# A change to a kernel

A Trainium2 kernel in raw Bass. Each change is traced through the code before it is run; then its result is given, and at the end why.

## The inputs

The reference program's inputs, by name, type and shape:

~~~text
x: float32 [8, 112, 256]
ctx_1024: float32 [8, 375, 256]
mask_1xSxS2_ik0: int32 [1, 112, 375]
mask_BxSxS2_ik1: int32 [8, 112, 375]
g_xattn: float32 [4]
g_ffn: float32 [4]
L0_xattn_qkv_w: float32 [768, 256]
L0_xattn_qkv_b: float32 [768]
L0_xattn_sa_out_w: float32 [256, 256]
L0_xattn_sa_out_b: float32 [256]
L0_xattn_in_proj_w: float32 [768, 256]
L0_xattn_in_proj_b: float32 [768]
L0_xattn_mha_out_w: float32 [256, 256]
L0_xattn_mha_out_b: float32 [256]
L0_xattn_lin1_w: float32 [1024, 256]
L0_xattn_lin1_b: float32 [1024]
L0_xattn_lin2_w: float32 [256, 1024]
L0_xattn_lin2_b: float32 [256]
L0_xattn_ln1_g: float32 [256]
L0_xattn_ln1_b: float32 [256]
L0_xattn_ln2_g: float32 [256]
L0_xattn_ln2_b: float32 [256]
L0_xattn_ln3_g: float32 [256]
L0_xattn_ln3_b: float32 [256]
L0_ffn_W_r: float32 [256, 256]
L0_ffn_W_k: float32 [256, 256]
L0_ffn_W_v: float32 [256, 256]
L0_ffn_mu_r: float32 [256]
L0_ffn_mu_k: float32 [256]
L1_xattn_Wq: float32 [256, 128]
L1_xattn_bq: float32 [128]
L1_xattn_Wk: float32 [256, 128]
L1_xattn_bk: float32 [128]
L1_xattn_Wv: float32 [256, 128]
L1_xattn_bv: float32 [128]
L1_xattn_Wo: float32 [128, 256]
L1_xattn_bo: float32 [256]
L1_ffn_gate_w: float32 [16, 256]
L1_ffn_Wg: float32 [16, 512, 256]
L1_ffn_Wu: float32 [16, 512, 256]
L1_ffn_Wd: float32 [16, 256, 512]
L1_ffn_Ws_g: float32 [512, 256]
L1_ffn_Ws_u: float32 [512, 256]
L1_ffn_Ws_d: float32 [256, 512]
L2_xattn_Wq: float32 [256, 256]
L2_xattn_bq: float32 [256]
L2_xattn_Wk: float32 [256, 256]
L2_xattn_bk: float32 [256]
L2_xattn_Wv: float32 [256, 256]
L2_xattn_bv: float32 [256]
L2_xattn_Wo: float32 [256, 256]
L2_xattn_bo: float32 [256]
L2_ffn_ln1_w: float32 [2, 256]
L2_ffn_ln1_b: float32 [2, 256]
L2_ffn_ln2_w: float32 [2, 256]
L2_ffn_ln2_b: float32 [2, 256]
L2_ffn_wq: float32 [2, 256, 256]
L2_ffn_wk: float32 [2, 256, 256]
L2_ffn_wv: float32 [2, 256, 256]
L2_ffn_wo: float32 [2, 256, 256]
L2_ffn_bq: float32 [2, 256]
L2_ffn_bk: float32 [2, 256]
L2_ffn_bv: float32 [2, 256]
L2_ffn_bo: float32 [2, 256]
L2_ffn_gate_w: float32 [2, 256, 8]
L2_ffn_gate_b: float32 [2, 8]
L2_ffn_e_w1: float32 [2, 8, 256, 1024]
L2_ffn_e_b1: float32 [2, 8, 1024]
L2_ffn_e_w2: float32 [2, 8, 1024, 256]
L2_ffn_e_b2: float32 [2, 8, 256]
L3_xattn_w_q: float32 [256, 1024]
L3_xattn_w_k: float32 [256, 1024]
L3_xattn_w_v: float32 [256, 1024]
L3_xattn_w_o: float32 [1024, 256]
L3_ffn_w_gate: float32 [1024, 256]
L3_ffn_w_up: float32 [1024, 256]
L3_ffn_w_down: float32 [256, 1024]
~~~

## The kernel

This version passes the check below. Parts that the changes do not touch are left out, as marked.

~~~python
from contextlib import ExitStack
import numpy as np
import concourse.bass as bass
from concourse import mybir
F32 = mybir.dt.float32
BF16 = mybir.dt.bfloat16
I32 = mybir.dt.int32
U32 = mybir.dt.uint32
ALU = mybir.AluOpType
ACT = mybir.ActivationFunctionType
AX_X = mybir.AxisListType.X
B, T, C = 8, 112, 256
# ... lines 13 to 15 left out
LANES = 4
ITERS = B // LANES
# ... lines 18 to 21 left out
KEY_TILES, KEY_W = 3, S2 // 3
# ... lines 23 to 41 left out
class Signal:
    def __init__(self, sem, base, times, lanes):
        self.sem, self.base, self.times, self.lanes = sem, base, times, lanes
    def at(self, it, r=0, j=0):
        return self.sem, it * (self.times * self.lanes) + (self.base + r * self.lanes + j + 1)
# ... lines 47 to 56 left out
        sem, base = known[name]
# ... lines 58 to 61 left out
    def __init__(self, tiles, heads, d, keys, key_tiles, wq, wk, wv, bq=None, bk=None, bv=None,
                 mask=None, guard=False, masked=None, by_parity=None, q_rows=None, turned=None):
        self.tiles, self.heads, self.d, self.keys, self.key_tiles = tiles, heads, d, keys, key_tiles
# ... lines 65 to 85 left out
def flamingo(nc, A, out):
    ctx = ExitStack()
    with ctx:
# ... lines 89 to 99 left out
        X = sb("x_state", [T, B, C])
# ... lines 101 to 114 left out
        x_mean = sb("x_mean", [T, B])
# ... lines 116 to 138 left out
        tiny = sb("tiny", [T, 20, LANES])
# ... lines 140 to 144 left out
        stream = sb("stream", [P, 8192])
        LB = 4864
        arena = sb("arena", [P, LANES * LB])
        at = {"n": 0}
# ... lines 149 to 181 left out
        xn, xa, y, xT, cT, qT, kT, V, E, PT, spread, wide, ga, accs, split, E_odd = ([] for _ in range(16))
        off = {}
        for j in range(LANES):
# ... lines 185 to 187 left out
            xn.append(cut(arena, 256)[0:T, :])
            off["n"] = at["n"] - 256 - j * LB
            E_odd.append(arena[:, j * LB + off["n"] + T:j * LB + off["n"] + T + S2])
            y.append(cut(arena, 256)[0:T, :])
            xT.append(three(cut(arena, 2 * T), 2))
            off["q"] = at["n"] - j * LB
# ... lines 194 to 196 left out
            off["e"] = at["n"] - j * LB
            E.append(cut(arena, 4 * T))
            off["p"] = at["n"] - j * LB
            PT.append(cut(arena, 4 * T))
            ga.append(arena[0:T, j * LB + off["e"]:j * LB + off["e"] + 512])
            off["s"] = at["n"] - j * LB
            spread.append(cut(arena, P)[0:T, :])
            at["n"] += at["n"] % 2
            off["c"] = at["n"] - j * LB
            cT.append(three(cut(arena, 2 * S2), 2))
            off["w"] = at["n"] - j * LB
            wide.append(cut(arena, 1024))
            accs.append(three(arena[0:T, j * LB + off["w"] + 256:j * LB + off["w"] + 256 + 2 * C], 2))
            assert at["n"] <= (j + 1) * LB, at["n"] - j * LB
        assert 2 * 2 * 4 * T <= off["e"] * 1
        maskb = [w[0:T, 512:512 + S2] for w in wide]
        OT = [three(w[:, 0:8 * T], 8) for w in wide]
        lanes = arena[:, :].rearrange("p (j w) -> p j w", j=LANES)
        PT_all = lanes[:, :, off["p"]:off["p"] + 4 * T]
        PT_odd = [lanes[:, :, off["w"] + 2 * T:off["w"] + 5 * T],
                  stream[:, 24 * P:24 * P + LANES * 3 * T].rearrange("p (j w) -> p j w", j=LANES)]
# ... lines 218 to 223 stand in the diff
            return lanes[:, 2 * h:2 * h + 2, start:start + n]
        qx = [a[:, 0:128].bitcast(BF16) for a in xa]
        xqT = [three(a[:, 0, :].bitcast(BF16), 2) for a in xT]
        hq = [a[0:T, :, :].rearrange("p k s -> p (k s)")[:, 0:512].bitcast(BF16) for a in cT]
        hqT = [three(stream[:, j * 4 * T:(j + 1) * 4 * T].bitcast(BF16), 8) for j in range(LANES)]
        n = 16 * T
        h_rows = [[w[0:T, :] for w in wide], [stream[0:T, n + j * FF:n + (j + 1) * FF] for j in range(LANES)]]
        n += LANES * FF
        x_rows = [[stream[0:T, n + j * 2 * C:n + j * 2 * C + C] for j in range(LANES)], xn]
        x_steps = [[stream[0:T, n + j * 2 * C + C:n + (j + 1) * 2 * C] for j in range(LANES)], y]
        assert n + LANES * 2 * C <= 8192
        assert off["w"] + 1024 + 20 * LANES <= LB
        tinies = [tiny, three(arena[0:T, off["w"] + 1024:off["w"] + 1024 + 20 * LANES], 20)]
        gate_bank, up_bank, turn_bank, down_bank = [bank[5], bank[0], bank[2]], [bank[6], bank[1], bank[3]], bank_bf[4], bank[7]
        gate_rows = [[arena[0:E2, j * LB + at_:j * LB + at_ + T] for j in range(LANES)]
                     for at_ in (off["s"], off["c"] + 520)]
        gate_rows_all = [lanes[0:E2, :, at_:at_ + T] for at_ in (off["s"], off["c"] + 520)]
        acc_pairs = [[lanes[0:T, 2 * h:2 * h + 2, off["w"] + 256 + it * C:off["w"] + 256 + (it + 1) * C]
                      for h in range(2)] for it in range(ITERS)]
        h2w = [three(arena[:, j * LB + off["c"]:j * LB + off["c"] + 2 * KC * T], 2) for j in range(LANES)]
        n = off["c"] + 72
# ... lines 245 to 248 left out
        before = arena[0:T, LB + n:LB + n + T]
# ... lines 250 to 255 left out
        assert n + P + 15 + E2 <= 3 * LB + off["w"]
# ... lines 257 to 267 left out
        tok_got = stream[0:T, 4096:8192].rearrange("t (i j k c) -> t i j k c", i=ITERS, j=LANES, k=TOP2)
# ... lines 269 to 274 left out
        def row(name, n=T):
            return rows[0:n, ROWS.index(name), :]
        def row2(l, name, n=T):
            return rows[0:n, l * len(ROWS2) + ROWS2.index(name), :]
        NORM_A, NORM_B, NORM_A2, NORM_B2 = range(4)
        def f_norms(l):
            return (0, 2, 4, 5) if l == 0 else (0, 1, 2, 3)
        def norm_counts(n, of_x=1):
            m = n - of_x
            return dict(stats_done=m, var_ready=m, veps_ready=2 * m, rstd_ready=2 * m, normed=n)
        def attn_counts(a):
            m, g = a.tiles, a.tiles * a.steps
            return dict(kq_out=m, v_out=m, k_ready=0 if a.whole_pairs else m, q_ready=m, v_ready=m, scores=g,
                        v_split=m if a.paired else 0, rowmin_ready=g, probs=g, probs_turned=g, probs_T=g, probs_rest_T=g, probs_used=g,
                        rinv_ready=m * (2 if a.guard else 1), rinv_spread=m, rinv_out=m, rinv_T=m, o_T=m)
# ... lines 290 to 299 left out
        a0 = Attention(2, 4, 32, S2, KEY_TILES, w_q0, w_k0, w_v0, "l0_bq", "l0_bk", row("l0_bv", KEY_W),
                       mask=no_mask, masked=twice, turned=turned_wide)
        a1 = Attention(1, 1, 128, S2, KEY_TILES, w_q1, w_k1, w_v1, "l1_bq", "l1_bk", row("l1_bv", KEY_W),
                       mask=lambda j: maskb[0], guard=True, masked=twice, turned=turned_wide)
        a2 = Attention(2, 8, 16, S2, KEY_TILES, w_q2, w_k2, w_v2, "l2_bq", "l2_bk", row("l2_bv", KEY_W),
                       mask=lambda j: maskb[j], masked=twice, turned=turned_stream,
                       by_parity=V_keys, q_rows=parity_q)
        af = [Attention(2, 8, 16, T, 1, w_f[l][0], w_f[l][1], w_f[l][2], f"f{l}_bq", f"f{l}_bk",
                        row2(l, "bv"), mask=lambda j: causal[:, :],
# ... lines 309 to 312 left out
        use = {k: n * ITERS for n, k in enumerate(("l0x", "l0f", "l1x", "rt", "l2x", "f0", "l3x", "l3f"))}
        s_xst, s_xvar, s_xveps, s_xrstd = (make(n) for n in ("x_summed", "x_var_ready", "x_veps_ready", "x_rstd_ready"))
        p_x = phase(1, x_added=1)
        p_l0x = phase(ITERS, one + ("rows_made",), **norm_counts(4), turned=3, xT_ready=3, proj_out=3, residual=2, rows_made=3, summed=1,
                      x_shifted=1, x_added=1, hid=1, hid_a=1, hid_b=1, **attn_counts(a0))
        p_l0f = phase(ITERS, one + ("mixed_prev", "mixed"), **norm_counts(1), turned=1, mixed_prev=2, mixed=2, rk=1, k_relu=1, k_sq=1, sig=1, proj_out=1, gated=1, x_added=1)
        p_l1x = phase(ITERS, one, **norm_counts(1), turned=1, xT_ready=1, proj_out=1, x_added=1,
                      **attn_counts(a1))
        p_rt = phase(ITERS, one, **norm_counts(1), turned=1, xT_ready=1, xT_spread=1, logits=1, lmax=1,
                     lexp=1, linv=1, scored=1)
        two = dict(lanes=2)
        p_ex = phase(E1 // EX_SLOTS, gu_out=1, e_gelu=1, e_hid=1, e_out=1, e_kept=1, lanes=EX_SLOTS)
        p_sh = phase(B // 2, gu_out=1, e_gelu=1, e_hid=1, e_out=1, added=1, **two)
        p_l2x = phase(ITERS, one, **norm_counts(1), turned=1, xT_ready=1, proj_out=1, x_added=1,
                      mask_ready=1, **attn_counts(a2))
        p_f, p_m = [], []
# ... lines 329 to 334 left out
        p_m.append(phase(MAX_TURNS, lanes=1, tok_turned=TOK_SLOTS, tok_xT=TOK_SLOTS, tok_h_out=2 * TOK_SLOTS,
                         tok_gelu=2 * TOK_SLOTS, tok_y_out=TOK_SLOTS, tok_y_kept=TOK_SLOTS))
        p_m.append(phase(ITERS, lanes=1, gu_out=2 * SEQ_ITEMS, e_gelu=2 * SEQ_ITEMS,
                         e_out=SEQ_ITEMS, added=SEQ_ITEMS))
# ... lines 339 to 370 left out
        def x_stats(v, u, group, ready=None):
            for j in range(LANES):
                if ready is not None:
                    wait_first(v, *ready(j))
                v.bn_stats(x_sums[:, j, :], x_at(group, j)).then_inc(s_xst, 1)
            for j in range(LANES):
                wait_first(v, s_xst, u * LANES + (j + 1))
                v.bn_aggr(x_mv[:, j, :], x_sums[:, j, :]).then_inc(s_xvar, 1)
            turn_of = bass.ds(group * LANES, LANES)
            wait_first(v, s_xvar, u * LANES + LANES)
            v.tensor_copy(x_mean[:, turn_of], x_mv[:, :, 0])
            v.tensor_scalar(x_veps[:, turn_of], x_mv[:, :, 1], EPS, None, ALU.add).then_inc(s_xveps, 1)
# ... lines 383 to 386 left out
        def x_norm(v, k, p, it, dst):
            wait_first(v, s_xrstd, it + (use[k] + 1))
            for j in range(LANES):
                b = it * LANES + j
                v.tensor_scalar(dst(j), x_at(it, j), x_mean[:, bass.ds(b, 1)], x_rstd[:, bass.ds(b, 1)],
                                ALU.subtract, ALU.mult).then_inc(p["normed"].sem, 1)
        def x_stats_ahead(v, k, p, it):
            x_stats(v, it + (use[k] + 1), (ITERS - 1) - it, lambda j: p["x_added"].at(it - 1, 0, j))
        def norm_stats(v, p, it, r, src, ready=None):
            for h in range(2):
                for j in range(2 * h, 2 * h + 2):
                    if ready is not None:
# ... lines 399 to 410 left out
        def norm_apply(v, p, it, r, src, dst):
            for j in range(LANES):
                if j % 2 == 0:
                    v.wait_ge(*p["rstd_ready"].at(it, 2 * r + j // 2))
                v.tensor_scalar(dst(j), src(j), mv[:, j, 0:1], rstd[:, j:j + 1], ALU.subtract,
                                ALU.mult).then_inc(p["normed"].sem, 1)
# ... lines 417 to 419 left out
        def turn(pe, p, it, r, rn, src, idle=0, free=None):
            keep_busy(pe, bank_t[3], idle)
            for j in range(LANES):
                if free is not None:
                    pe.wait_ge(*free(j))
                pe.wait_ge(*p["normed"].at(it, rn, j))
                for c in range(KC):
                    last = pe.transpose(bank_t[j][:, c * T:(c + 1) * T], src[j][:, c * P:(c + 1) * P],
                                        ident[0:T, 0:T])
                last.then_inc(p["turned"].sem, 1)
# ... lines 430 to 453 left out
            return last
        Q_AT = 384
# ... lines 456 to 465 stand in the diff
                else:
                    pe.wait_ge(*p["rowmin_ready"].at(it, m * a.steps - 1, j))
                k = keys_of(j)
# ... lines 469 to 471 left out
            def values_of(m, j):
# ... lines 473 to 475 left out
                k = keys_of(j)
# ... lines 477 to 512 left out
            def outputs_of(r):
                m, s = r // a.steps, r % a.steps
                if s == 0:
                    if m:
                        pe.wait_ge(*p["o_T"].at(it, m - 1))
# ... lines 518 to 521 left out
                for first in range(0, LANES, a.strips):
                    for i in range(n):
                        for j in range(first, min(first + a.strips, LANES)):
# ... lines 525 to 545 left out
            for m in range(a.tiles):
                for s in range(a.steps):
# ... lines 548 to 556 left out
                    more = m + 1 < a.tiles
                    if more:
# ... lines 559 to 563 left out
                    if more:
                        keys_queries(m + 1, 2)
                        keys_queries(m + 1, 3)
                    if not more and onto is not None:
# ... lines 568 to 583 left out
        def attend_vector(v, a, p, it, between=None):
# ... lines 585 to 640 left out
            def scale_heads(m):
                v.wait_ge(*p["probs_used"].at(it, (m + 1) * a.steps - 1))
                v.wait_ge(*p["rinv_T"].at(it, m))
                v.tensor_tensor(OT_all[:, :, m * T:(m + 1) * T], three(outs[:, 0:LANES * T], LANES), inv_all,
                                ALU.mult).then_inc(p["o_T"].sem, 1)
# ... lines 646 to 651 left out
            for m in range(a.tiles):
                for s in range(a.steps):
# ... lines 654 to 661 left out
                    more = m + 1 < a.tiles
# ... lines 663 to 677 left out
        def attend_scalar(act, a, p, it):
# ... lines 679 to 709 left out
                act.copy(inv_all, three(turned_inv[:, 0:LANES * T], LANES)).then_inc(p["rinv_T"].sem, 1)
            for j in range(LANES):
                keep_k(0, j)
            for m in range(a.tiles):
# ... lines 714 to 723 left out
                more = m + 1 < a.tiles
# ... lines 725 to 732 left out
        def attend_gpsimd(g, a, p, it, between=None):
# ... lines 734 to 749 left out
        def add_on(pe, j, row_of, residual=False, more=None):
            pe.matmul(bank_s[j][0:T, 0:C], ident[0:T, 0:T], row_of, start=True, stop=False)
            if residual:
                for c in range(KC):
                    pe.matmul(bank_s[j][0:T, c * P:(c + 1) * P], xT[j][:, c, :], ident[:, :], start=False, stop=False)
            if more is not None:
                pe.matmul(bank_s[j][0:T, 0:C], ident[0:T, 0:T], more, start=False, stop=False)
        def project_out(pe, p, it, r, w, ready, onto=False, stop=True):
# ... lines 758 to 766 left out
        def add_gated(v, p, it, src, gate, ready):
            for j in range(LANES):
                v.wait_ge(*ready(j))
                v.scalar_tensor_tensor(x_at(it, j), src(j), gates[0:T, gate:gate + 1], x_at(it, j), ALU.mult,
                                       ALU.add).then_inc(p["x_added"].sem, 1)
        at["n"] = 0
        xn_all = cut(arena, B * C)[0:T, :].rearrange("t (b c) -> t b c", b=B)
# ... lines 774 to 806 left out
        end = {k: (v.sem, v.base + n) for k, (v, n) in {
# ... lines 808 to 813 left out
        def _(sp):
# ... lines 815 to 862 left out
            sp.wait_ge(*end["l0x"])
# ... lines 864 to 868 left out
            sp.wait_ge(*end["l1x"])
# ... lines 870 to 886 left out
            sp.wait_ge(*end["sh"])
            for it in range(ITERS):
                for j in range(LANES):
                    context("l2", it, j, p_l2x["v_out"].at(0, a2.tiles - 1, j) if it else None)
                    if it:
                        sp.wait_ge(*p_l2x["rowmin_ready"].at(0, a2.tiles * a2.steps - 1, j))
                    load(maskb[j].bitcast(I32), A["mask2"][it * LANES + j], s_maskl[j])
            sp.wait_ge(*end["l2x"])
# ... lines 895 to 914 left out
            for r in range(1, TOK_SLOTS):
                if r == 2:
                    sp.wait_ge(*end["f0"])
# ... lines 918 to 927 left out
            for it in range(ITERS):
                sp.wait_ge(*p_f[1]["ids_ready"].at(it))
                for r in range(SEQ_ITEMS):
# ... lines 931 to 933 left out
                    if n == 2:
                        sp.wait_ge(*p_f[1]["g_out"].at(ITERS - 1, 0, LANES - 1))
# ... lines 936 to 944 left out
            for it in range(ITERS):
                for j in range(LANES):
                    sp.wait_ge(*p_l3f["x_added"].at(it, 0, j))
# ... lines 948 to 951 left out
        def _(g):
            g.memset(minus_half[:, :], -0.5).then_inc(s_half, 1)
            g.memset(one_col[:, :], 1.0).then_inc(s_half, 1)
            g.memset(zero_col[:, :], 0.0).then_inc(s_half, 1)
            g.wait_ge(s_half, 3)
# ... lines 957 to 967 left out
            for it in range(ITERS):
# ... lines 969 to 972 left out
                for n, name in enumerate(("ln3_g", "ln3_b")):
                    g.tensor_scalar(made[:, n, :], row(name), gates[0:T, 0:1], None, ALU.mult)                        .then_inc(p["rows_made"].sem, 1)
                g.tensor_tensor(made[:, 2, :], row("ln2_b"), row("lin2_b"), ALU.add).then_inc(p["rows_made"].sem, 1)
# ... lines 976 to 980 left out
                for j in range(LANES):
                    g.wait_ge(*p["normed"].at(it, 2, j))
                    g.tensor_tensor(xa[j], xn[j], row("ln2_g"), ALU.mult).then_inc(p["residual"].sem, 1)
                for j in range(LANES):
                    g.wait_ge(*p["residual"].at(it, 0, j))
                    g.tensor_tensor(xa[j], xa[j], made[:, 2, :], ALU.add).then_inc(p["residual"].sem, 1)
# ... lines 987 to 991 left out
            g.wait_ge(s_set, 4)
            def rstds_twice(group):
                of, n = slice(group * LANES, (group + 1) * LANES), 3 + 5 * group
                a, b = tiny[:, 15, :], tiny[:, 18, :]
                g.wait_ge(s_xrstd, use["f0"] + group + 1)
                g.tensor_tensor(a, x_rstd[:, of], x_rstd[:, of], ALU.mult).then_inc(s_half, 1)
                g.wait_ge(s_half, n + 1)
                g.tensor_tensor(b, a, x_mv[:, :, 1], ALU.mult).then_inc(s_half, 1)
                g.wait_ge(s_half, n + 2)
                g.tensor_scalar(a, b, EPS, None, ALU.add).then_inc(s_half, 1)
                g.wait_ge(s_half, n + 3)
                g.tensor_tensor(b, a, minus_half[0:T, :], ALU.pow).then_inc(s_half, 1)
                g.wait_ge(s_half, n + 4)
                g.tensor_tensor(tiny[:, 16 + group, :], b, x_rstd[:, of], ALU.mult).then_inc(s_half, 1)
# ... lines 1006 to 1019 left out
            g.wait_ge(*p["normed"].at(0, f_norms(0)[NORM_B2], LANES - 1))
# ... lines 1021 to 1064 left out
            g.wait_ge(*p_f[1]["g_out"].at(ITERS - 1, 0, LANES - 1))
# ... lines 1066 to 1079 left out
        def _(act):
# ... lines 1081 to 1165 left out
            def gate_exp(p, it):
                act.wait_ge(*p["g_diff"].at(it))
                act.activation(tiny[:, 1, :], tiny[:, 0, :], ACT.Exp).then_inc(p["g_exp"].sem, 1)
# ... lines 1169 to 1186 left out
            for l in range(2):
                p = p_f[l]
                first2 = f_norms(l)[NORM_A2]
                for it in range(ITERS):
# ... lines 1191 to 1198 left out
                    for j in range(LANES):
                        wait_first(act, *p["normed"].at(0, first2 + it, j))
                        act.copy(accs[j][:, it, :], bank_s[j][0:T, 0:C]).then_inc(p["acc_kept"].sem, 1)
# ... lines 1202 to 1248 left out
        def _(pe):
            pe.wait_ge(s_x, 16 * 4)
            pe.wait_ge(s_set, 2)
# ... lines 1252 to 1269 left out
            pe.matmul(bank[3][0:T, 0:C], ident[0:T, 0:T], row("sa_b"), start=True, stop=False)
# ... lines 1271 to 1281 left out
            pe.wait_ge(s_half, 3)
            turn_rows_of(bank[1], (ROWS.index("ln1_g"), ROWS.index("ln1_b"), ROWS.index("ln2_g"), ROWS.index("ln2_b")))
            for it in range(ITERS):
                p = p_l0x
                turn(pe, p, it, 0, 0, xn, 8)
                pe.wait_ge(s_folded, 5)
                for j in range(LANES):
                    add_on(pe, j, row("sa_b"))
# ... lines 1290 to 1295 left out
                turn(pe, p, it, 1, 1, xn, 14)
                pe.wait_ge(s_wl3, 16 * 3)
                attend_tensor(pe, a0, p, it, 1, lambda j: cT[j], ctx_ready("l0"),
                              lambda j: add_on(pe, j, row("l0_bo"), residual=True))
                pe.wait_ge(s_wo0, 16 * 10)
                project_out(pe, p, it, 1, w_o0, lambda j: p["o_T"].at(it, a0.tiles - 1), onto=True)
                turn(pe, p, it, 2, 2, xn, 14)
# ... lines 1303 to 1307 left out
                                       [(w_l1[:, c, m * P:(m + 1) * P], xT[j][:, c, :]) for c in range(KC)])
                    last.then_inc(p["hid"].sem, 1)
                pe.wait_ge(*p["hid_b"].at(it, 0, LANES - 1))
# ... lines 1311 to 1317 stand in the diff
                    mr, mk = qT[j], three(PT[j][:, 0:2 * T], 2)
                    matmuls(pe, bank_s[j][0:T, 0:C], [(mr[:, c, :], w_r[:, c, :]) for c in range(KC)])
                    for m in range(KC):
                        last = matmuls(pe, bank_t[j][:, m * T:(m + 1) * T],
                                       [(w_k[:, c, m * P:(m + 1) * P], mk[:, c, :]) for c in range(KC)])
                    last.then_inc(p["rk"].sem, 1)
                pe.wait_ge(*p["sig"].at(it, 0, LANES - 1))
# ... lines 1325 to 1333 stand in the diff
            for it in range(ITERS):
                for j in range(LANES):
                    pe.wait_ge(*p["normed"].at(it, 0, j))
                    for c in range(KC):
                        last = pe.transpose(bank_t[j][:, c * T:(c + 1) * T],
# ... lines 1339 to 1344 stand in the diff
                pe.wait_ge(*p["xT_spread"].at(it, 0, LANES - 1))
                pe.wait_ge(*p["lexp"].at(it, 0, LANES - 1))
            pe.wait_ge(*p["scored"].at(ITERS - 1, 0, LANES - 1))
# ... lines 1348 to 1353 left out
            for b in range(B):
                if b == 0:
                    pe.wait_ge(s_sel, 4)
                for k in range(KC):
                    last = pe.matmul(bank[b][:, k * CAP * E1:(k + 1) * CAP * E1], xn_all[:, b, k * P:(k + 1) * P],
# ... lines 1359 to 1397 left out
            for i in range(B // 2):
# ... lines 1399 to 1408 left out
                            [(hbuf[s][:, m * T:(m + 1) * T], w_sd[:, m, :]) for m in range(4)]
                            + [(selT[:, b, h, :], expert_rows[:, b, h, :]) for h in range(2)])\
                        .then_inc(p_sh["e_out"].sem, 1)
# ... lines 1412 to 1418 stand in the diff
            def add_gate_bias(p, l, it):
                if it == 0:
                    pe.wait_ge(*p["g_val"].at(1, 0, LANES - 1))
# ... lines 1422 to 1458 left out
            def turn_second(it):
                p = p_f[1]
                keep_busy(pe, bank_t[3], 14)
                for j in range(LANES):
                    pe.wait_ge(*p["normed"].at(0, NORM_A2 + it, j))
                    for c in range(KC):
                        last = pe.matmul(bank[7][:, j * KC + c:j * KC + c + 1], xn[j][:, c * P:(c + 1) * P],
                                         tiny[:, 14, 0:1], start=True, stop=True)
                last.then_inc(p["hmean_sum"].sem, 1)
                for j in range(LANES):
                    for c in range(KC):
                        last = pe.transpose(turned_second(j, c), xn[j][:, c * P:(c + 1) * P], ident[0:T, 0:T])
                    last.then_inc(p["turned"].sem, 1)
            for l in range(2):
                p, first, at_norm = p_f[l], (xn, y), f_norms(l)
# ... lines 1474 to 1484 stand in the diff
                        pe.wait_ge(*p["hmean_ready"].at(it))
                        for j in range(LANES):
# ... lines 1487 to 1491 left out
                    turn(pe, p, it, 1, (at_norm[NORM_A2 + it]) - it * p["normed"].times, [h[:, it, :] for h in hrow], 14)
# ... lines 1493 to 1524 left out
                for i in range(ITERS):
                    add_gate_bias(p_f[0], 0, i)
# ... lines 1527 to 1556 left out
                pe.wait_ge(*end["f0"])
# ... lines 1558 to 1570 left out
                pe.wait_ge(s_half, 3)
# ... lines 1572 to 1585 left out
            for it in range(ITERS):
                p = p_l3x
                turn(pe, p, it, 0, 0, xn if it else [a[:, 0, :] for a in accs], 12 if it else 0,
                     None if it else lambda j: p_m[1]["added"].at(0, ITERS * SEQ_ITEMS - 2 + min(j, 1)))
                attend_tensor(pe, a3, p, it, 0, lambda j: cT[j], ctx_ready("l3"))
                if it:
                    turn_quantized(0)
                project_out(pe, p, it, 0, w_o3, lambda j: p["o_T"].at(it, a3.tiles - 1))
            p = p_l3f
            def gate_up_of(u):
# ... lines 1596 to 1600 left out
                elif u:
                    pe.wait_ge(*p_l3x["x_added"].at(ITERS - 1, 0, 2 * u - 1))
# ... lines 1603 to 1616 left out
            def down_of(it, j):
                if it or j:
                    pe.wait_ge(*p["x_added"].at(it, 0, j - 1))
# ... lines 1620 to 1651 left out
        def _(v):
            v.wait_ge(s_x, 16 * 4)
            x_stats(v, use["l0x"], 0)
            v.tensor_copy(ident_bf[:, :], ident[:, :]).then_inc(p_x["x_added"].sem, LANES)
            v.tensor_scalar(omu[:, :], col("mu_r", 0, 4), -1.0, 1.0, ALU.mult, ALU.add).then_inc(s_set, 1)
            v.tensor_reduce(parity[:, :], col("head_rows", 0, 8).rearrange("p (n k) -> p k n", k=2), AX_X, ALU.add)\
                .then_inc(s_set, 1)
            v.wait_ge(s_half, 3)
            v.wait_ge(s_set, 2)
            v.tensor_scalar(parity_q[:, :], parity[:, :], -a2.scale, None, ALU.mult).then_inc(s_set, 1)
            v.wait_ge(s_wsum, 1)
            v.tensor_copy(parity_row[:, :, :], three(bank[0][:, 0:2 * P], 2)).then_inc(s_set, 1)
            v.wait_ge(s_folded, 1)
            v.wait_ge(s_raw3, 16)
            for it in range(ITERS):
                p = p_l0x
                x_norm(v, "l0x", p, it, lambda j: xn[j])
                x_stats_ahead(v, "l0x", p, it)
                norm_stats(v, p, it, 0, lambda j: bank_s[j][0:T, 0:C], lambda j: p["proj_out"].at(it, 0, j))
                norm_apply(v, p, it, 0, lambda j: bank_s[j][0:T, 0:C], lambda j: xn[j])
                attend_vector(v, a0, p, it)
                norm_stats(v, p, it, 1, lambda j: bank_s[j][0:T, 0:C], lambda j: p["proj_out"].at(it, 1, j))
                norm_apply(v, p, it, 1, lambda j: bank_s[j][0:T, 0:C], lambda j: xn[j])
                for j in range(LANES):
                    v.wait_ge(*p["hid"].at(it, 0, j))
                    for m in range(4, 8):
# ... lines 1678 to 1683 stand in the diff
                        v.wait_ge(*p["residual"].at(it, 1, j))
                        v.tensor_tensor(y[j], bank_s[j][0:T, 0:C], xa[j], ALU.add).then_inc(p["summed"].sem, 1)
                        wait_first(v, *p["summed"].at(it, 0, j))
# ... lines 1687 to 1690 left out
                def scaled_of(h):
                    for j in range(2 * h, 2 * h + 2):
                        v.wait_ge(*p["var_ready"].at(it, 2, j))
                        v.scalar_tensor_tensor(y[j], y[j], mv[:, j, 0:1], made[:, 0, :], ALU.subtract,
                                               ALU.mult).then_inc(p["normed"].sem, 1)
# ... lines 1696 to 1702 stand in the diff
                sums_of(0)
                scaled_of(0)
                sums_of(1)
# ... lines 1706 to 1718 stand in the diff
                    for i in range(4):
                        last = v.scalar_tensor_tensor(
                            pair_of(h, (off["q"] if i < 2 else off["p"]) + i % 2 * T, T),
                            psum[:, 4 + 2 * h:6 + 2 * h, i % 2 * T:(i % 2 + 1) * T], col("mu_r", i),
                            pair_of(h, off["e"] + i * T, T), ALU.mult, ALU.add)
                    last.then_inc(p["mixed"].sem, 1)
                for j in range(LANES):
# ... lines 1726 to 1752 stand in the diff
                        .then_inc(p["lmax"].sem, 1)
                for j in range(LANES):
                    v.wait_ge(*p["lexp"].at(it, 0, j))
# ... lines 1756 to 1787 left out
            for i in range(B // 2):
# ... lines 1789 to 1791 left out
                for s in range(2):
                    b = 2 * i + s
                    v.wait_ge(*p_sh["e_out"].at(i, 0, s))
                    v.scalar_tensor_tensor(X[:, b, :], bank[3 * s + 2][0:T, 0:C], gates[0:T, 5:6], X[:, b, :],
# ... lines 1796 to 1805 stand in the diff
                    v.tensor_scalar(maskb[j], maskb[j].bitcast(I32), 0.0, BIG, ALU.is_equal, ALU.mult)\
# ... lines 1807 to 1812 stand in the diff
                    v.wait_ge(*p["g_out"].at(it, 0, LANES - 1))
                    v.tensor_tensor(gsm[:, 0, :, :], three(bank[7][0:T, 256:256 + LANES * E2], LANES),
                                    gate_b[:, 1, :].unsqueeze(1).broadcast_to([T, LANES, E2]), ALU.add)\
# ... lines 1816 to 1824 left out
                v.tensor_tensor(tiny[:, 0, :], gsm[:, 1, :, 1], gsm[:, 1, :, 0], ALU.subtract)\
# ... lines 1826 to 1833 left out
            def gates_second(p, l, it):
# ... lines 1835 to 1845 left out
                v.tensor_scalar(tiny[:, 2, :], tiny[:, 1, :], 1.0, None, ALU.add).then_inc(p["g_step"].sem, 1)
                v.wait_ge(*p["g_step"].at(it, l + 0))
                v.reciprocal(tiny[:, 3, :], tiny[:, 2, :]).then_inc(p["g_step"].sem, 1)
                v.wait_ge(*p["g_step"].at(it, l + 1))
                v.tensor_tensor(tiny[:, 4, :], tiny[:, 3, :], tiny[:, 1, :], ALU.mult).then_inc(p["g_step"].sem, 1)
                v.wait_ge(*((s_picks, it * TOP2 + TOP2) if l == 0 else p["g_step"].at(it)))
                v.wait_ge(*p["g_step"].at(it, l + 2))
                for k in range(TOP2):
                    chosen_k = picks_of[:, of, k, :] if l == 0 else gsm[:, 2 + k, :, :]
                    v.tensor_tensor(gsm[:, 2 + k, :, :], chosen_k,
                                    tiny[:, 3 + k, :].unsqueeze(2).broadcast_to([T, LANES, E2]), ALU.mult)\
# ... lines 1857 to 1860 left out
                v.tensor_copy(cw[:, of, :], tiny[:, 3:3 + TOP2, :].rearrange("t k j -> t j k"))\
                    .then_inc(p["cw_spread"].sem, LANES)
            def add_tokens(it, j):
                v.wait_ge(s_yg[j], TOP2 * (it + 1) * 16)
                for k in range(TOP2):
                    if k:
                        v.wait_ge(s_tokadd, it * SEQ_ITEMS + TOP2 * j + 1)
                    v.scalar_tensor_tensor(accs[j][:, it, :], tok_got[:, it, j, k, :], cw[:, it * LANES + j, k:k + 1],
                                           accs[j][:, it, :], ALU.mult, ALU.add).then_inc(s_tokadd, 1)
            def acc(it):
                return lambda j: accs[j][:, it, :]
            def norm_of_tokens(p, it, add=False):
                for h in range(2):
                    for j in range(2 * h, 2 * h + 2):
                        if add:
                            add_tokens(it, j)
                        v.wait_ge(s_tokadd, it * SEQ_ITEMS + TOP2 * (j + 1))
                        v.bn_stats(stats[:, j, :], accs[j][:, it, :]).then_inc(p["stats_done"].sem, 1)
# ... lines 1879 to 1890 stand in the diff
                    v.tensor_scalar(accs[j][:, it, :], X[:, b, :], x_mean[:, b:b + 1], x_rstd[:, b:b + 1], ALU.subtract,
                                    ALU.mult).then_inc(p["normed"].sem, 1)
            def summed_out(j):
# ... lines 1894 to 1906 left out
            def add_pair(n):
# ... lines 1908 to 1912 left out
                dst = accs[j][:, it, :]
                v.scalar_tensor_tensor(dst, bank[4 + n % 2][0:T, 0:C], cw[:, it * LANES + j, k:k + 1], dst,
                                       ALU.mult, ALU.add).then_inc(p_m[1]["added"].sem, 1)
            def add_l2_ffn(it):
                for j in range(LANES):
                    b = it * LANES + j
                    v.wait_ge(*p_m[1]["added"].at(0, TOP2 * b + 1))
                    v.scalar_tensor_tensor(X[:, b, :], accs[j][:, it, :], gates[0:T, 6:7], X[:, b, :], ALU.mult,
                                           ALU.add).then_inc(s_gadd, 1)
            v.wait_ge(*end["l2x"])
            for l in range(2):
                p = p_f[l]
# ... lines 1925 to 1931 stand in the diff
                                                   4: lambda: norm_once(p, 1, (0, 1)), 5: lambda: norm_once(p, 1, (2, 3))})
                else:
                    v.wait_ge(*end["f0"])
                    v.wait_ge(*p_f[0]["cw_spread"].at(ITERS - 1, 0, LANES - 1))
                    v.memset(tiny[:, 14, 0:1], 1.0 / T)
                    norm_of_tokens(p, 0, True)
                    norm_apply(v, p, 0, NORM_A, acc(0), lambda j: xn[j])
# ... lines 1939 to 1942 left out
                second_norm(p, l, 0, (lambda j: hrow[j][:, 0, :]) if l == 0 else (lambda j: xn[j]))
                attend_vector(v, af[l], p, 1, {1: lambda: gates_second(p, l, 0)})
                second_norm(p, l, 1, (lambda j: hrow[j][:, 1, :]) if l == 0 else (lambda j: xn[j]))
                gates_second(p, l, 1)
                if l == 1:
                    v.wait_ge(*p["cw_spread"].at(ITERS - 1, 0, LANES - 1))
                    for it in range(ITERS):
                        v.wait_ge(*p["acc_ready"].at(it, 0, LANES - 1))
                        for r in range(SEQ_ITEMS):
                            add_pair(it * SEQ_ITEMS + r)
                            if it and r == 0:
                                x_norm(v, "l3x", p_l3x, 0, acc(0))
                        add_l2_ffn(it)
                        if it == 0:
                            x_stats(v, use["l3x"], 0, lambda j: (s_gadd, j + 1))
# ... lines 1958 to 2014 left out
            def normalize_x(it):
                x_norm(v, "l3f", p_l3f, it, lambda j: x_rows[it][j])
            def largest_x(it):
                for j in range(LANES):
                    v.wait_ge(*p_l3f["normed"].at(it, 0, j))
                    v.tensor_reduce(tinies[it][:, 0, j:j + 1], x_rows[it][j], AX_X, ALU.max, apply_absolute_value=True)\
                        .then_inc(p_l3f["rows_step"].sem, 1)
            def scale_x(it):
                t, done, first = tinies[it], p_l3f["tiny_done"], 5 * it
                v.wait_ge(*p_l3f["rows_step"].at(0, 0, X_MAX_AT[it] + LANES - 1))
                v.tensor_scalar(t[:, 1, :], t[:, 0, :], EPS, None, ALU.max).then_inc(done.sem, 1)
                v.wait_ge(*done.at(0, first))
                v.reciprocal(t[:, 2, :], t[:, 1, :]).then_inc(done.sem, 1)
                v.tensor_tensor(t[:, 6, :], t[:, 1, :], t[:, 1, :], ALU.mult).then_inc(done.sem, 1)
                v.wait_ge(*done.at(0, first + 1))
                v.tensor_scalar(t[:, 3, :], t[:, 2, :], 127.0, None, ALU.mult).then_inc(done.sem, 1)
                v.wait_ge(*done.at(0, first + 2))
# ... lines 2032 to 2059 left out
            def scale_hidden(it):
                t, done, first = tinies[it], p_l3f["tiny_done"], 10 + 5 * it
# ... lines 2062 to 2064 left out
                v.wait_ge(*done.at(0, first))
                v.tensor_scalar(t[:, 10, :], t[:, 9, :], EPS, None, ALU.max).then_inc(done.sem, 1)
                v.wait_ge(*done.at(0, first + 1))
# ... lines 2068 to 2070 left out
                v.wait_ge(*done.at(0, first + 2))
# ... lines 2072 to 2090 left out
            def add_ffn(it, j):
                v.wait_ge(*p_l3f["proj_out"].at(it, 0, j))
                v.scalar_tensor_tensor(x_at(it, j), down_bank[0:T, 0:C], tinies[it][:, 13, j:j + 1], x_at(it, j), ALU.mult,
                                       ALU.add).then_inc(p_l3f["x_added"].sem, 1)
# ... lines 2095 to 2109 left out
            lanes_of = range(LANES)
# ... lines 2111 to 2237 left out
~~~

## The check

Each version is built for the chip and then run in the instruction-level simulator with its race detector on. The run must end, and the outputs must be finite and agree with the reference within bounds. A version can fail by a data race, a semaphore race, a deadlock, NaN or inf, wrong values, a read of memory that it has not written, or a refusal by the build. The simulator fills memory that was never written with NaN and refuses most reads of bytes that still belong to an earlier tile.

## Change 1, to the kernel above

~~~diff
--- before.py
+++ after.py
@@ -218,6 +218,7 @@
         inv_all, OT_all = lanes[:, :, off["n"]:off["n"] + T], lanes[:, :, off["w"]:off["w"] + 8 * T]
         V_keys = [three(stream[:, j * 6 * P:(j + 1) * 6 * P], 2) for j in range(LANES)]
         V_rows = [three(w[:, 768:1024], 2) for w in wide]
+        first_rows = [stream[0:T, j * C:(j + 1) * C] for j in range(LANES)]
         sv_T = three(stream[:, 7168:7680], 4)
         made = three(stream[0:T, 6144:6912], 3)
         def pair_of(h, start, n):
@@ -456,10 +457,12 @@
         turned_inv, outs = bank[6], bank[7]
         def value_bank(j):
             return bank[4 + j % 2]
-        def attend_tensor(pe, a, p, it, rx, keys_of, keys_ready, onto=None):
+        def attend_tensor(pe, a, p, it, rx, keys_of, keys_ready, onto=None, free=None):
             def keys_queries(m, j):
                 f = slice(m * P, (m + 1) * P)
                 if m == 0:
+                    if free is not None:
+                        pe.wait_ge(*free(j))
                     pe.wait_ge(*p["xT_ready"].at(it, rx, j))
                     if keys_ready is not None:
                         pe.wait_ge(*keys_ready(it, j))
@@ -1311,7 +1314,9 @@
                 project_out(pe, p, it, 2, w_l2, lambda j: p["hid_a"].at(it, 0, j))
             for it in range(ITERS):
                 p = p_l0f
-                turn(pe, p, it, 0, 0, xn, 8)
+                turn(pe, p, it, 0, 0 if it else -1, xn, 8 if it else 0)
+                if it == 0:
+                    pe.wait_ge(*p_l0x["summed"].at(ITERS - 1, 0, LANES - 1))
                 keep_busy(pe, bank_s[3], 10)
                 for j in range(LANES):
                     pe.wait_ge(*p["mixed"].at(it, j // 2))
@@ -1325,9 +1330,10 @@
                 project_out(pe, p, it, 0, w_v, lambda j: p["k_sq"].at(it, 0, j))
             for it in range(ITERS):
                 p = p_l1x
-                turn(pe, p, it, 0, 0, xn, 8)
+                turn(pe, p, it, 0, 0, xn, 8 if it else 0)
                 attend_tensor(pe, a1, p, it, 0, lambda j: cT[j], ctx_ready("l1"),
-                              lambda j: add_on(pe, j, row("l1_bo")))
+                              lambda j: add_on(pe, j, row("l1_bo")),
+                              None if it else lambda j: p_l0f["gated"].at(ITERS - 1, 0, j))
                 project_out(pe, p, it, 0, w_o1, lambda j: p["o_T"].at(it, a1.tiles - 1), onto=True)
             pe.wait_ge(s_wl1, 16 * 13)
             p = p_rt
@@ -1339,6 +1345,8 @@
                                             xn_all[:, it * LANES + j, c * P:(c + 1) * P], ident[0:T, 0:T])
                     last.then_inc(p["turned"].sem, 1)
                 for j in range(LANES):
+                    if it == 0:
+                        pe.wait_ge(*p_l1x["x_added"].at(ITERS - 1, 0, j))
                     pe.wait_ge(*p["xT_ready"].at(it, 0, j))
                     matmuls(pe, bank_s[j][0:T, 0:E1], [(rxT[j][:, c, :], w_gate1[:, c, :]) for c in range(KC)])\
                         .then_inc(p["logits"].sem, 1)
@@ -1412,7 +1420,7 @@
                 pe.wait_ge(*p_sh["added"].at(i, 0, 1))
             for it in range(ITERS):
                 p = p_l2x
-                turn(pe, p, it, 0, 0, xn, 5)
+                turn(pe, p, it, 0, 0, xn if it else first_rows, 5 if it else 0)
                 attend_tensor(pe, a2, p, it, 0, lambda j: cT[j], ctx_ready("l2"),
                               lambda j: add_on(pe, j, row("l2_bo")))
                 project_out(pe, p, it, 0, w_o2, lambda j: p["o_T"].at(it, a2.tiles - 1), onto=True)
@@ -1474,11 +1482,12 @@
                 if l == 1:
                     pe.wait_ge(s_wf1, 80)
                 for it in range(ITERS):
-                    turn(pe, p, it, 0, (at_norm[NORM_A + it]) - it * p["normed"].times, first[it], 0 if it else 30,
+                    turn(pe, p, it, 0, (at_norm[NORM_A + it]) - it * p["normed"].times, first[it], 0 if it else ([0, 45][l]),
                          (lambda j: p["xT_ready"].at(0, 1, 3 if j == 2 else j) if l == 1 and j < 3
                           else p["g_val"].at(0, 0, j)) if it else None)
                     attend_tensor(pe, af[l], p, it, 0, lambda j: xT[j], None,
-                                  lambda j: add_on(pe, j, row2(l, "bo"), more=accs[j][:, it, :]))
+                                  lambda j: add_on(pe, j, row2(l, "bo"), more=accs[j][:, it, :]),
+                                  None if it or l else lambda j: p_l2x["x_added"].at(ITERS - 1, 0, j))
                     project_out(pe, p, it, 0, w_f[l][3], lambda j: p["o_T"].at(it, af[l].tiles - 1), onto=True)
                     if l == 1:
                         turn_second(it)
@@ -1678,6 +1687,11 @@
                         last = v.tensor_scalar(OT[j][:, m, :], bank_t[j][:, (m - 4) * T:(m - 3) * T],
                                                col("lin1_b", m), 0.0, ALU.add, ALU.max)
                     last.then_inc(p["hid_b"].sem, 1)
+                if it == ITERS - 1:
+                    v.memset(lanes[:, :, off["e"]:off["e"] + 4 * T].rearrange("p j (i t) -> p j i t", t=T)[:, :, :, 0:1], 0.0)\
+                        .then_inc(s_set, LANES)
+                    v.wait_ge(*p["residual"].at(it, 0, LANES - 1))
+                    x_norm(v, "l0f", p_l0f, 0, lambda j: xn[j])
                 def sums_of(h):
                     for j in range(2 * h, 2 * h + 2):
                         v.wait_ge(*p["proj_out"].at(it, 2, j))
@@ -1696,7 +1710,7 @@
                 def added_of(h):
                     v.wait_ge(*p["rstd_ready"].at(it, 4 + h))
                     for j in range(2 * h, 2 * h + 2):
-                        v.wait_ge(*p["normed"].at(it, 3, j))
+                        v.wait_ge(*p["normed"].at(it, 4 if it == ITERS - 1 else 3, j))
                         v.wait_ge(*p["x_shifted"].at(it, 0, j))
                         v.scalar_tensor_tensor(x_at(it, j), y[j], rstd[:, j:j + 1], x_at(it, j), ALU.mult,
                                                ALU.add).then_inc(p["x_added"].sem, 1)
@@ -1706,13 +1720,11 @@
                 added_of(0)
                 scaled_of(1)
                 added_of(1)
-            v.wait_ge(*end["l0x"])
-            v.memset(lanes[:, :, off["e"]:off["e"] + 4 * T].rearrange("p j (i t) -> p j i t", t=T)[:, :, :, 0:1], 0.0)\
-                .then_inc(s_set, LANES)
             v.wait_ge(s_set, 4 + LANES)
             for it in range(ITERS):
                 p = p_l0f
-                x_norm(v, "l0f", p, it, lambda j: xn[j])
+                if it:
+                    x_norm(v, "l0f", p, it, lambda j: xn[j])
                 x_stats_ahead(v, "l0f", p, it)
                 for h in range(2):
                     v.wait_ge(*p["mixed_prev"].at(it, h))
@@ -1726,27 +1738,31 @@
                     v.wait_ge(*p["k_relu"].at(it, 0, j))
                     v.tensor_tensor(OT[j][:, 0:2, :], V[j][:, 0:2, 0:T], V[j][:, 0:2, 0:T], ALU.mult)\
                         .then_inc(p["k_sq"].sem, 1)
+                if it == ITERS - 1:
+                    x_norm(v, "l1x", p_l1x, 0, lambda j: xn[j])
                 for j in range(LANES):
                     v.wait_ge(*p["proj_out"].at(it, 0, j))
                     v.wait_ge(*p["sig"].at(it, 0, j))
                     v.tensor_tensor(xa[j], y[j], bank_s[j][0:T, 0:C], ALU.mult).then_inc(p["gated"].sem, 1)
                 add_gated(v, p, it, lambda j: xa[j], 4, lambda j: p["gated"].at(it, 0, j))
-            v.wait_ge(*end["l0f"])
             v.wait_ge(s_const, 16 * 6)
             v.tensor_scalar(maskb[0], maskb[0].bitcast(I32), 0.0, BIG, ALU.is_equal, ALU.mult).then_inc(s_set, 1)
             v.wait_ge(s_set, 5 + LANES)
             for it in range(ITERS):
                 p = p_l1x
-                x_norm(v, "l1x", p, it, lambda j: xn[j])
+                if it:
+                    x_norm(v, "l1x", p, it, lambda j: xn[j])
                 x_stats_ahead(v, "l1x", p, it)
                 attend_vector(v, a1, p, it)
+                if it == ITERS - 1:
+                    x_norm(v, "rt", p_rt, 0, lambda j: xn_all[:, j, :])
                 add_gated(v, p, it, lambda j: bank_s[j][0:T, 0:C], 1, lambda j: p["proj_out"].at(it, 0, j))
             p = p_rt
-            v.wait_ge(*end["l1x"])
             for it in range(ITERS):
-                x_norm(v, "rt", p, it, lambda j: xn_all[:, it * LANES + j, :])
-                if it == 0:
-                    x_stats(v, use["rt"] + 1, 1)
+                if it:
+                    x_norm(v, "rt", p, it, lambda j: xn_all[:, it * LANES + j, :])
+                else:
+                    x_stats(v, use["rt"] + 1, 1, lambda j: p_l1x["x_added"].at(ITERS - 1, 0, j))
                 for j in range(LANES):
                     v.wait_ge(*p["logits"].at(it, 0, j))
                     v.tensor_reduce(rsc[:, 0, j:j + 1], bank_s[j][0:T, 0:E1], AX_X, ALU.max, negate=True)\
@@ -1796,10 +1812,19 @@
                                            ALU.mult, ALU.add).then_inc(p_sh["added"].sem, 1)
                 if i == 1:
                     x_stats(v, use["l2x"], 0, lambda j: p_sh["added"].at(j // 2, 0, j % 2))
+                if i == 2:
+                    x_norm(v, "l2x", p_l2x, 0, lambda j: first_rows[j])
+            def norm_twice(p, it, dst, lanes_of):
+                v.wait_ge(s_half, 3 + 5 * (it + 1))
+                for j in lanes_of:
+                    b = it * LANES + j
+                    v.tensor_scalar(dst[j], X[:, b, :], x_mean[:, b:b + 1], tiny[:, 16 + it, j:j + 1], ALU.subtract,
+                                    ALU.mult).then_inc(p["normed"].sem, 1)
             v.wait_ge(*end["sh"])
             for it in range(ITERS):
                 p = p_l2x
-                x_norm(v, "l2x", p, it, lambda j: xn[j])
+                if it:
+                    x_norm(v, "l2x", p, it, lambda j: xn[j])
                 x_stats_ahead(v, "l2x", p, it)
                 for j in range(LANES):
                     v.wait_ge(s_maskl[j], it * 16 + 16)
@@ -1807,6 +1832,8 @@
                         .then_inc(p["mask_ready"].sem, 1)
                 v.wait_ge(*p["mask_ready"].at(it, 0, LANES - 1))
                 attend_vector(v, a2, p, it)
+                if it == ITERS - 1:
+                    norm_twice(p_f[0], 0, xn, range(LANES))
                 add_gated(v, p, it, lambda j: bank_s[j][0:T, 0:C], 2, lambda j: p["proj_out"].at(it, 0, j))
             def gates_first(p, l, it):
                 if l == 1:
@@ -1879,12 +1906,6 @@
                     for j in range(2 * h, 2 * h + 2):
                         v.wait_ge(*p["stats_done"].at(0, it, j))
                         v.bn_aggr(mv[:, j, :], stats[:, j, :]).then_inc(p["var_ready"].sem, 1)
-            def norm_twice(p, it, dst, lanes_of):
-                v.wait_ge(s_half, 3 + 5 * (it + 1))
-                for j in lanes_of:
-                    b = it * LANES + j
-                    v.tensor_scalar(dst[j], X[:, b, :], x_mean[:, b:b + 1], tiny[:, 16 + it, j:j + 1], ALU.subtract,
-                                    ALU.mult).then_inc(p["normed"].sem, 1)
             def norm_once(p, it, lanes_of):
                 for j in lanes_of:
                     b = it * LANES + j
@@ -1925,7 +1946,6 @@
                 v.wait_ge(s_rows2, 16 if l == 0 else 32)
                 lanes_of = range(LANES)
                 if l == 0:
-                    norm_twice(p, 0, xn, lanes_of)
                     norm_once(p, 0, lanes_of)
                     x_stats(v, use["f0"] + 1, 1)
                     attend_vector(v, af[l], p, 0, {1: lambda: norm_twice(p, 1, y, (0, 1)), 2: lambda: norm_twice(p, 1, y, (2, 3)),
~~~

### Trace

1. Diff in order.
- `first_rows`: names `stream[0:T, 0:1024]`.
- `attend_tensor`: gains `free`, waited on before the keys and queries of tile 0.
- PE l0f: first `turn` uses rn=-1 and idle 0, then waits on `summed`.
- PE l1x: idle 0 on the first trip, `free` on `gated`.
- PE rt: waits on `x_added` before `logits`.
- PE l2x: reads `first_rows` on the first trip.
- PE f0/f1: idle 0 and 45, `free` on l2x `x_added` for f0.
- Vector l0x: on the last trip the E memset and the l0f norm move in, and `added_of` waits on index 4.
- Vector l0f, l1x: next phase's first norm moves in (`xn`, then `xn_all`); the l0x, l0f and l1x `end` waits go.
- Vector rt: `x_stats` gains a ready argument.
- Vector sh: l2x norm at i==2 into `first_rows`.
- Vector l2x: `norm_twice` moves ahead of the last `add_gated`.

2. Is the swapped `normed` count of l0x right? `at` gives `it*(times*lanes) + base + r*lanes + j + 1`. With times=4 and base b, trip 1 has b+16 after trip 0. Indices 0, 1 and 2 bring it to b+28. The moved `x_norm` gives b+29..b+32, and `scaled_of` gives b+33..b+36. PE waits on l0f at(0,-1,j) = (b+32)-4+j+1 = b+29+j, which is the moved norm. `added_of` waits on l0x at(1,4,j) = b+16+16+j+1 = b+33+j, which is `scaled_of`. On trip 0 index 3 is b+13+j, as before. The l0f trip 1 norm then makes b+37..b+40, its at(1,0,j). The numbers agree.

3. Are the statistics ready? `use` is 0, 2, 4, 6, 8, 10 for l0x..f0. The l0f norm waits for `s_xrstd` 3; u=2, group 0, is issued by `x_stats_ahead` in l0x trip 1, before it. It reads X group 0, whose last add was trip 0. The l1x norm needs 5 (u=4, in l0f trip 1), the rt norm 7 (u=6, in l1x trip 1), the l2x norm 9 (u=8, issued at i==1). Each x_stats precedes its norm on Vector, and no later statistics of group 0 come between.

4. Does the l0f norm overwrite a live `xn`? Readers on l0x trip 1 are `turn(...,2,2,xn)` and GpSimd's `xa = xn * ln2_g`. Vector has waited on `hid` of all four lanes, issued behind that turn, and the Trainium skill's page on TensorE says matmuls complete in program order. The line `v.wait_ge(*p["residual"].at(it, 0, LANES - 1))` covers the four GpSimd reads; the second residual round reads `xa`. Closed.

5. E memset: it writes column 0 of four T-wide strips at `off["e"]` in each lane. The a0 reads of E precede `o_T` and so `hid`. `s_set` still goes 4 to 8 on one engine before `wait_ge(s_set, 4 + LANES)`, and the mask conversion makes 9. The removed `end` waits are apparently counts of Vector's own `x_added`; their definition is left out, and `(v.sem, v.base + n)` fits that.

6. PE's early l0f turn writes `bank_t`. The hidden second half is read by Vector there; PE has waited on `hid_b` lane 3, and `project_out` on each `hid_a`. `keep_busy(pe, bank_s[3], 10)` touches bank_s, which `sums_of` reads, but the new wait on `summed` at(1,0,3) precedes it. The idle count in `turn` is 0, so the earlier keep_busy writes nothing of note. Closed.

7. l0f to l1x. On trip 1 the norm into `xn` follows the `k_relu` waits, which lie behind the l0f turn. PE turns into `bank_t` after its project_out waited on `k_sq`, hence after `k_relu` read those banks. bank_s[j] still holds the product read by `gated`; `free` waits on `gated` at(1,0,j) before the tile 0 keys. The matmul lines for keys and queries are left out, but the per-lane wait matches a per-lane bank. `xT` is not used in the printed l0f matmuls, so the early copy harms nothing visible.

8. l1x to rt. `xn_all[:, 0:4, :]` is arena columns 0..1023 of lane 0: xn, y, xT and nearby. Does any live read remain? After `attend_vector` ends, `scale_heads` has read `inv_all` at `off["n"]` on the same engine, behind `probs_used` and `rinv_T`. What is left is the output product on PE from OT in `wide`, and the gated add from bank_s. Neither is in these columns.
The turn for rt writes banks 4..7; bank 7 (`outs`) was read by `scale_heads`, ahead of the norm, and bank 6 by the `rinv_T` copy. `logits` writes bank_s[j] after `x_added` at(1,0,j). `x_stats` of group 1 has its own ready waits, as `add_gated` is just before it.

9. sh to l2x. At i==2 `first_rows` is written: stream columns 0..1023, partitions 0..111. What does stream hold then? Expert weight placement and the DMA lines are left out, so overlap with a late expert or shared weight cannot be settled. Vector has passed `e_out` of i=2, so all PE expert work is complete. The printed l2 mask and context loads wait on `end["sh"]`. Next writer of this range is `V_keys`; values follow `v_out`, behind all four turns on PE. PE reads `first_rows` only after `normed` at(0,0,j), and banks 2 and 5 are drained by the `added` waits. No fault is visible.
Could the i==2 wait hang? The rstd maker's place in its queue is left out; u=8 was already published at i==1.

10. l2x to f0. `norm_twice` waits for s_half 8. `rstds_twice(0)` raises 3 to 8 after s_xrstd 11, i.e. u=10, group 0, issued in l2x trip 1 before attention. So the data feeding it does not depend on the final add. Where GpSimd calls it is left out; a wait there on the end of l2x would close a cycle, and none is printed. `x_mv` is next written by `x_stats(v, use["f0"] + 1, 1)`, after this wait.
`normed` of l2x is complete at 8 counts before f0's begin. The helper is now defined before its first call, with the same body. `xn` is free: the E_odd reads sit behind `probs_used`, and `inv_all` was read by Vector.

11. f0 on PE: turn into banks 4..7 follows `o_T`, then `free` waits on l2x `x_added` per lane before bank_s is overwritten. `norm_once` writes `accs`, over OT, only after `add_gated` waited on `proj_out`. For l=1 `free` is None and only the keep-busy count changes, 30 to 45, in the same bank.

12. Operands: all reads and writes of the moved norms are fp32 SBUF on T rows from partition 0, legal forms already used. Memory does not grow, as `first_rows` is a view.

13. Every moved norm has its count, its rows and its bank guard accounted for. The riskiest access is the write of `first_rows` into stream during the shared expert, followed by the early `s_half` wait; the `e_out` waits and the u=10 statistics close what is printed. The forecast is a pass, with the left-out placement and GpSimd order as the remaining risk.

Verdict before the run: it passes the check (chance of passing: 77 in 100).

### Result

The version failed with a data race.

~~~text
RaceCondition: Single-core race (core 0)
WRITE(arena) without proper synchronization with prior op READ(arena) which is DVE instruction #489, but this WRITE is only synchronized with DVE instructions through #488.
Prior Instruction I-14158 : DVE TensorTensor wait:S[rinv_T]>=6 out=[dt.float32@arena_set+3750:[[19456, 128], [4864, 4], [1, 112]]] in=[dt.float32@psum_set+3584:[[4096, 128], [1, 448]], dt.float32@arena_set+256:[[19456, 128], [4864, 4], [1, 112]]] op=AluOpType.mult  update:S[o_T]++1
Current Instruction I-14162 : DVE TensorScalarPtr out=[dt.float32@arena_set+256:[[19456, 112], [1, 256]]] in=[dt.float32@x_state_set+256:[[2048, 112], [1, 256]], dt.float32@x_mean_set+1:[[8, 112], [1, 1]], dt.float32@x_rstd_set+1:[[8, 112], [1, 1]]] op0=AluOpType.subtract reverse0=False op1=AluOpType.mult reverse1=False apply_transpose=False is_tensor_scalar_addr=False is_scalar_tensor_tensor=False is_tensor_tensor_scan=False negate_second_output=False  update:S[normed]++1
  Fil
~~~

## Trying a fix

The message, cut after "Fil", names two DVE instructions. I-14158 is `scale_heads`: it reads `inv_all` at arena+256, 112 columns per lane, and raises `o_T`. I-14162 writes 256 columns at arena+256 from x_state+256, so it is `xn_all[:, 1, :]` of the rt norm. Both touch lane 0's columns 256 to 367. The norm, moved from behind `v.wait_ge(*end["l1x"])` to directly after `attend_vector`, waits only for statistics. Its synchronization ends at #488, and the read is #489. Queue order does not close it. A repair can wait for the last `o_T`; later `proj_out` would undo the advance. `off["n"]` is the start of `xn`, so the moved `norm_twice` in l2x overwrites `inv_all` likewise and needs the same wait.

~~~diff
--- before.py
+++ after.py
@@ -1756,4 +1756,5 @@
                 attend_vector(v, a1, p, it)
                 if it == ITERS - 1:
+                    v.wait_ge(*p["o_T"].at(it, a1.tiles - 1))
                     x_norm(v, "rt", p_rt, 0, lambda j: xn_all[:, j, :])
                 add_gated(v, p, it, lambda j: bank_s[j][0:T, 0:C], 1, lambda j: p["proj_out"].at(it, 0, j))
@@ -1834,4 +1835,5 @@
                 attend_vector(v, a2, p, it)
                 if it == ITERS - 1:
+                    v.wait_ge(*p["o_T"].at(it, a2.tiles - 1))
                     norm_twice(p_f[0], 0, xn, range(LANES))
                 add_gated(v, p, it, lambda j: bank_s[j][0:T, 0:C], 2, lambda j: p["proj_out"].at(it, 0, j))
~~~

Each new wait uses the count that `project_out` already waits for, and Vector has issued its producer earlier, so no count changes and no cycle arises. Completion of `scale_heads` then precedes both overwrites. The remaining risk is a second fault behind the first: other users of lane 0's columns 0 to 1023 in left-out lines, the placement of `first_rows` in `stream`, or GpSimd's place for `rstds_twice`. The moves before l1x's end ran without a message, which favours a pass. Chance of passing: 77 in 100.

The patched version passed the check.

The pass confirms that the two `o_T` waits suffice in this check; nothing was run on a chip. The patch cures the fault: Vector waits for completion of the last `inv_all` read before it overwrites those columns. It gives up only overlap of that instruction's tail with the moved norm, and keeps both guarded norms ahead of their `add_gated`. The l2x wait was not tested alone, so its race is not proven. No further place shows in the printed lines.

## Why change 1 failed

The deciding rule comes from the message: this checker wants an earlier Vector read ordered by a wait or an explicit drain before Vector's overwrite. Before the change, `add_gated` waited on `proj_out`, whose matmuls PE issues behind `o_T`, and that protected both norms.

Chip: unclear. The message reports a write after a read on one engine. The stale results that the Trainium skill's Vector page measures come from a same-engine read after a write; the page also says that an instruction that is not held starts earlier.

The trace in hindsight. Step 8 went wrong: "`scale_heads` has read `inv_all` at `off["n"]` on the same engine". It took issue order for completion. Step 10 repeats this with "`inv_all` was read by Vector".

The kernel's waits between dependent Vector instructions, such as the `summed` and `g_step` waits, pointed to completion waits. Step 13 then counts every moved norm's rows as accounted for, which rests on these two statements and does not hold for the rt norm, nor, by the same reading, for the f0 norm.

Step 9 says `e_out` of i=2 completes "all PE expert work". That can hold for the routed experts only: the shared loop has four trips, so its i=3 remains. The patched version writes `first_rows` at the same point and passes.

To carry over. When a Vector write is moved ahead of a cross-engine wait, list the aliases of its destination that the preceding Vector instructions read, and require an explicit drain or a wait on the last reader's own increment or on one that is ordered after it, as `proj_out` was here. In this checker, order on the Vector queue does not close a write after a read.
